# Kernel-weight hi/lo preparation in the first chunk: smaller steps, spread over the units, with staging buffers moved to the MLP activations

A Trainium2 kernel in raw Bass, reviewed for correctness before it was run.

## The reference

~~~python
import numpy as np
import jax
import jax.numpy as jnp
def _softmax(x, axis=-1):
    return jax.nn.softmax(x, axis=axis)
def _gelu(x):
    return jax.nn.gelu(x, approximate=True)
def _silu(x):
    return jax.nn.silu(x)
def _sigmoid(x):
    return jax.nn.sigmoid(x)
def _layernorm(x, axis=-1, eps=1e-05):
    m = jnp.mean(x, axis=axis, keepdims=True)
    v = jnp.var(x, axis=axis, keepdims=True)
    return (x - m) / jnp.sqrt(v + eps)
def _scatter_add(tgt, idx, src, axis=0):
    return tgt.at[idx].add(src)
def _segment_sum(src, seg, n):
    return jax.ops.segment_sum(src, seg, n)
kernel_name = 'mk_dlrm_tower_d1_rec_r8_52bc2c'
def setup_inputs(seed: int=0):
    np.random.seed(seed)
    _w = jnp.asarray
    def _rec_inputs():
        import jax
        import jax.numpy as jnp
        _tk = jax.random.key(seed)
        dense_ctx = jax.random.normal(jax.random.fold_in(_tk, 190), (2048, 16), jnp.float32)
        ids = jnp.stack([jax.random.randint(jax.random.fold_in(_tk, 200 + f), (2048,), 0, v, jnp.int32) for f, v in enumerate([1250, 1000, 125000, 1000, 125000, 1250, 12500, 125000, 1000, 1250, 1250, 12500, 12500, 1000, 1250, 12500, 12500, 1000, 1000, 12500, 12500, 1000, 12500, 1000, 1250, 1000, 1250, 1250, 1000, 1250, 1000, 1000])], axis=1)
        tbl_0 = 0.05 * jax.random.normal(jax.random.fold_in(_tk, 500 + 0), (1250, 64), jnp.float32)
        tbl_1 = 0.05 * jax.random.normal(jax.random.fold_in(_tk, 500 + 1), (1000, 64), jnp.float32)
        tbl_2 = 0.05 * jax.random.normal(jax.random.fold_in(_tk, 500 + 2), (125000, 64), jnp.float32)
        tbl_3 = 0.05 * jax.random.normal(jax.random.fold_in(_tk, 500 + 3), (1000, 64), jnp.float32)
        tbl_4 = 0.05 * jax.random.normal(jax.random.fold_in(_tk, 500 + 4), (125000, 64), jnp.float32)
        tbl_5 = 0.05 * jax.random.normal(jax.random.fold_in(_tk, 500 + 5), (1250, 64), jnp.float32)
        tbl_6 = 0.05 * jax.random.normal(jax.random.fold_in(_tk, 500 + 6), (12500, 64), jnp.float32)
        tbl_7 = 0.05 * jax.random.normal(jax.random.fold_in(_tk, 500 + 7), (125000, 64), jnp.float32)
        tbl_8 = 0.05 * jax.random.normal(jax.random.fold_in(_tk, 500 + 8), (1000, 64), jnp.float32)
        tbl_9 = 0.05 * jax.random.normal(jax.random.fold_in(_tk, 500 + 9), (1250, 64), jnp.float32)
        tbl_10 = 0.05 * jax.random.normal(jax.random.fold_in(_tk, 500 + 10), (1250, 64), jnp.float32)
        tbl_11 = 0.05 * jax.random.normal(jax.random.fold_in(_tk, 500 + 11), (12500, 64), jnp.float32)
        tbl_12 = 0.05 * jax.random.normal(jax.random.fold_in(_tk, 500 + 12), (12500, 64), jnp.float32)
        tbl_13 = 0.05 * jax.random.normal(jax.random.fold_in(_tk, 500 + 13), (1000, 64), jnp.float32)
        tbl_14 = 0.05 * jax.random.normal(jax.random.fold_in(_tk, 500 + 14), (1250, 64), jnp.float32)
        tbl_15 = 0.05 * jax.random.normal(jax.random.fold_in(_tk, 500 + 15), (12500, 64), jnp.float32)
        tbl_16 = 0.05 * jax.random.normal(jax.random.fold_in(_tk, 500 + 16), (12500, 64), jnp.float32)
        tbl_17 = 0.05 * jax.random.normal(jax.random.fold_in(_tk, 500 + 17), (1000, 64), jnp.float32)
        tbl_18 = 0.05 * jax.random.normal(jax.random.fold_in(_tk, 500 + 18), (1000, 64), jnp.float32)
        tbl_19 = 0.05 * jax.random.normal(jax.random.fold_in(_tk, 500 + 19), (12500, 64), jnp.float32)
        tbl_20 = 0.05 * jax.random.normal(jax.random.fold_in(_tk, 500 + 20), (12500, 64), jnp.float32)
        tbl_21 = 0.05 * jax.random.normal(jax.random.fold_in(_tk, 500 + 21), (1000, 64), jnp.float32)
        tbl_22 = 0.05 * jax.random.normal(jax.random.fold_in(_tk, 500 + 22), (12500, 64), jnp.float32)
        tbl_23 = 0.05 * jax.random.normal(jax.random.fold_in(_tk, 500 + 23), (1000, 64), jnp.float32)
        tbl_24 = 0.05 * jax.random.normal(jax.random.fold_in(_tk, 500 + 24), (1250, 64), jnp.float32)
        tbl_25 = 0.05 * jax.random.normal(jax.random.fold_in(_tk, 500 + 25), (1000, 64), jnp.float32)
        tbl_26 = 0.05 * jax.random.normal(jax.random.fold_in(_tk, 500 + 26), (1250, 64), jnp.float32)
        tbl_27 = 0.05 * jax.random.normal(jax.random.fold_in(_tk, 500 + 27), (1250, 64), jnp.float32)
        tbl_28 = 0.05 * jax.random.normal(jax.random.fold_in(_tk, 500 + 28), (1000, 64), jnp.float32)
        tbl_29 = 0.05 * jax.random.normal(jax.random.fold_in(_tk, 500 + 29), (1250, 64), jnp.float32)
        tbl_30 = 0.05 * jax.random.normal(jax.random.fold_in(_tk, 500 + 30), (1000, 64), jnp.float32)
        tbl_31 = 0.05 * jax.random.normal(jax.random.fold_in(_tk, 500 + 31), (1000, 64), jnp.float32)
        _rk = jax.random.fold_in(_tk, 7)
        W_top1 = 0.0428746 * jax.random.normal(jax.random.fold_in(_tk, 801), (544, 512), jnp.float32)
        W_top2 = 0.0441942 * jax.random.normal(jax.random.fold_in(_tk, 802), (512, 256), jnp.float32)
        W_top3 = 0.0625 * jax.random.normal(jax.random.fold_in(_tk, 803), (256, 1), jnp.float32)
        b_top1 = jnp.zeros((512,), jnp.float32)
        b_top2 = jnp.zeros((256,), jnp.float32)
        return (dense_ctx, ids, tbl_0, tbl_1, tbl_2, tbl_3, tbl_4, tbl_5, tbl_6, tbl_7, tbl_8, tbl_9, tbl_10, tbl_11, tbl_12, tbl_13, tbl_14, tbl_15, tbl_16, tbl_17, tbl_18, tbl_19, tbl_20, tbl_21, tbl_22, tbl_23, tbl_24, tbl_25, tbl_26, tbl_27, tbl_28, tbl_29, tbl_30, tbl_31, W_top1, b_top1, W_top2, b_top2, W_top3)
    dense_ctx, ids, tbl_0, tbl_1, tbl_2, tbl_3, tbl_4, tbl_5, tbl_6, tbl_7, tbl_8, tbl_9, tbl_10, tbl_11, tbl_12, tbl_13, tbl_14, tbl_15, tbl_16, tbl_17, tbl_18, tbl_19, tbl_20, tbl_21, tbl_22, tbl_23, tbl_24, tbl_25, tbl_26, tbl_27, tbl_28, tbl_29, tbl_30, tbl_31, W_top1, b_top1, W_top2, b_top2, W_top3 = _rec_inputs()
    def _L0_rec_setup():
        import jax, jax.numpy as jnp
        import numpy as np
        B, F, D = (512, 32, 64)
        II, JJ = np.triu_indices(F, k=1)
        P = II.shape[0]
        key = jax.random.key(seed)
        kx, kk = jax.random.split(key)
        x = jax.random.normal(kx, (B, F, D), dtype=jnp.float32)
        kernels = jax.random.normal(kk, (P, D, D), dtype=jnp.float32) * 0.001
        return {'x': x, 'kernels': kernels}
    _L0_rec_all = _L0_rec_setup()
    _L0_rec_in = {k: v for k, v in _L0_rec_all.items() if k in ('kernels',)}
    del _L0_rec_all
    return {'dense_ctx': dense_ctx, 'ids': ids, 'tbl_0': tbl_0, 'tbl_1': tbl_1, 'tbl_2': tbl_2, 'tbl_3': tbl_3, 'tbl_4': tbl_4, 'tbl_5': tbl_5, 'tbl_6': tbl_6, 'tbl_7': tbl_7, 'tbl_8': tbl_8, 'tbl_9': tbl_9, 'tbl_10': tbl_10, 'tbl_11': tbl_11, 'tbl_12': tbl_12, 'tbl_13': tbl_13, 'tbl_14': tbl_14, 'tbl_15': tbl_15, 'tbl_16': tbl_16, 'tbl_17': tbl_17, 'tbl_18': tbl_18, 'tbl_19': tbl_19, 'tbl_20': tbl_20, 'tbl_21': tbl_21, 'tbl_22': tbl_22, 'tbl_23': tbl_23, 'tbl_24': tbl_24, 'tbl_25': tbl_25, 'tbl_26': tbl_26, 'tbl_27': tbl_27, 'tbl_28': tbl_28, 'tbl_29': tbl_29, 'tbl_30': tbl_30, 'tbl_31': tbl_31, 'W_top1': W_top1, 'b_top1': b_top1, 'W_top2': W_top2, 'b_top2': b_top2, 'W_top3': W_top3, 'L0_rec_kernels': _L0_rec_in['kernels']}
def reference(dense_ctx, ids, tbl_0, tbl_1, tbl_2, tbl_3, tbl_4, tbl_5, tbl_6, tbl_7, tbl_8, tbl_9, tbl_10, tbl_11, tbl_12, tbl_13, tbl_14, tbl_15, tbl_16, tbl_17, tbl_18, tbl_19, tbl_20, tbl_21, tbl_22, tbl_23, tbl_24, tbl_25, tbl_26, tbl_27, tbl_28, tbl_29, tbl_30, tbl_31, W_top1, b_top1, W_top2, b_top2, W_top3, L0_rec_kernels):
    import jax
    import jax.numpy as jnp
    def _L0_rec_ref(x, kernels):
        import jax, jax.numpy as jnp
        import numpy as np
        B, F, D = (512, 32, 64)
        II, JJ = np.triu_indices(F, k=1)
        P = II.shape[0]
        z = jnp.sum(x, axis=-1)
        xi = x[:, II, :]
        xj = x[:, JJ, :]
        outer = jnp.einsum('bpd,pde,bpe->bp', xi, kernels, xj)
        return jnp.concatenate([z, outer], axis=1)
    e = jnp.stack([tbl_0[ids[:, 0]], tbl_1[ids[:, 1]], tbl_2[ids[:, 2]], tbl_3[ids[:, 3]], tbl_4[ids[:, 4]], tbl_5[ids[:, 5]], tbl_6[ids[:, 6]], tbl_7[ids[:, 7]], tbl_8[ids[:, 8]], tbl_9[ids[:, 9]], tbl_10[ids[:, 10]], tbl_11[ids[:, 11]], tbl_12[ids[:, 12]], tbl_13[ids[:, 13]], tbl_14[ids[:, 14]], tbl_15[ids[:, 15]], tbl_16[ids[:, 16]], tbl_17[ids[:, 17]], tbl_18[ids[:, 18]], tbl_19[ids[:, 19]], tbl_20[ids[:, 20]], tbl_21[ids[:, 21]], tbl_22[ids[:, 22]], tbl_23[ids[:, 23]], tbl_24[ids[:, 24]], tbl_25[ids[:, 25]], tbl_26[ids[:, 26]], tbl_27[ids[:, 27]], tbl_28[ids[:, 28]], tbl_29[ids[:, 29]], tbl_30[ids[:, 30]], tbl_31[ids[:, 31]]], axis=1)
    z = _L0_rec_ref(e, L0_rec_kernels)
    z = z.reshape(z.shape[0], -1)
    h = jnp.concatenate([z, dense_ctx], axis=1)
    h = jnp.maximum(h @ W_top1 + b_top1, 0.0)
    h = jnp.maximum(h @ W_top2 + b_top2, 0.0)
    y = h @ W_top3
    return y
_drawn_inputs = setup_inputs
def setup_inputs(seed=0):
    import zlib
    import numpy as np
    out = dict(_drawn_inputs(seed))
    spreads = {'b_top1': (0.0, 0.1), 'b_top2': (0.0, 0.1)}
    factors = {'L0_rec_kernels': 64.0}
    for name, (base, spread) in spreads.items():
        noise = np.random.default_rng([zlib.crc32(name.encode()), seed]).standard_normal(out[name].shape)
        drawn = base * np.exp(spread * noise) if base else spread * noise
        out[name] = jnp.asarray(drawn.astype(out[name].dtype))
    for name, factor in factors.items():
        out[name] = (out[name] * factor).astype(out[name].dtype)
    return out
~~~

## The kernel before

This version passed the check below.

~~~python
from contextlib import ExitStack
import concourse.bass as bass
from concourse import mybir
ALU = mybir.AluOpType
ACT = mybir.ActivationFunctionType
F32 = mybir.dt.float32
F32R = mybir.dt.float32r
I32 = mybir.dt.int32
P = 128
FEATURES = 32
D = 64
BATCH = 2048
DENSE = 16
H1 = 512
H2 = 256
CHUNK = 512
CHUNKS = BATCH // CHUNK
TILES = CHUNK // P
ROWS = FEATURES // 2
UNITS = [(m, a) for m in range(ROWS) for a in range(m + 1)]
NU = len(UNITS)
NB = NU // 2
LEFT = FEATURES - 1
KGROUPS = sum(2 * m + 1 for m in range(ROWS))
KBLOCK = 4
KBLOCKS = KGROUPS // KBLOCK
KCOLS = KBLOCK * P
KSLOTS = 4
GSLOTS = 4
XSLOTS = 4
TSLOTS = 3
PSLOTS = 4
ZGROUPS = 64
ZBANKS = -(-2 * NU // ZGROUPS)
Z_LAST_ROWS = 2 * (2 * NU % ZGROUPS) // 4
PAIR_PAD = 32
def unit_at(m, a):
    return m * (m + 1) // 2 + a
def k_groups(u):
    m, a = UNITS[u]
    return [m * m + 2 * a] if a == m else [m * m + 2 * a, m * m + 2 * a + 1]
K_LAST_UNIT = [next(u for u in range(NU) if KBLOCK * b + KBLOCK - 1 in k_groups(u)) for b in range(KBLOCKS)]
MLP_STEPS = ("h1 first", "h1 second", "h2", "y")
MLP_AT = {0: "h1 first", 2: "h1 second", 6: "h2", 9: "y"}
def chunk_order(first):
    order = [("turn", 0)] if first else [("turn", 0), ("turn", 1)]
    for u, (m, a) in enumerate(UNITS):
        if first:
            turn = m + 1 if a == max(0, m - 3) else ROWS
        else:
            turn = m + 2 if a == 0 else ROWS
            if u in MLP_AT:
                order.append(("mlp", MLP_AT[u]))
        if turn < ROWS:
            order.append(("turn", turn))
        order.append(("unit", u))
        if u % 2 == 1 and u >= 3:
            order.append(("sum", (u - 3) // 2))
    return order + [("sum", NB - 1), ("dense", 0)]
def psum_slots(first):
    users = [e for e in chunk_order(first) if e[0] in ("unit", "mlp")]
    return {e: (n % TSLOTS, users[n - TSLOTS] if n >= TSLOTS else None) for n, e in enumerate(users)}
PREP_BLOCKS = 4
PREP_STEPS = KBLOCKS // PREP_BLOCKS
PREP_COLS = PREP_BLOCKS * KCOLS // 2
PREP_HEAD = 3
PREP_FEATURE = LEFT - 8
def prep_steps(n, what):
    if what == "head":
        return range(PREP_HEAD)
    return [PREP_HEAD + n] if what == "unit" and PREP_HEAD + n < PREP_STEPS else []
def wait(eng, sem, c, per_chunk, n):
    if isinstance(c, int) and c * per_chunk + n <= 0:
        return
    eng.wait_ge(sem, c * per_chunk + n)
def program(nc, ids, dense, tables, kg, w1, w2, columns, y):
    ctx = ExitStack()
    with ctx:
        def sb(name, shape, dt=F32):
            return ctx.enter_context(nc.sbuf_tensor(name, shape, dt))
        def sem(name):
            return ctx.enter_context(nc.semaphore(name))
        x_hi = sb("x_hi", [P, LEFT, CHUNK], F32R)
        x_lo = sb("x_lo", [P, LEFT, CHUNK], F32R)
        x_pair = sb("x_pair", [P, XSLOTS, CHUNK])
        x_rows = sb("x_rows", [P, GSLOTS, TILES, 2 * D])
        k_ring = sb("k_ring", [P, KSLOTS, KCOLS], F32R)
        product = sb("product", [P, PSLOTS, 2, CHUNK])
        w1_sb = sb("w1_sb", [P, ZBANKS, H1])
        w2_sb = sb("w2_sb", [P, H1 // P, H2])
        columns_sb = sb("columns_sb", [P, H1 // P + 2 * (H2 // P)])
        b1_sb, b2_sb, w3_sb = columns_sb[:, 0:4], columns_sb[:, 4:6], columns_sb[:, 6:8]
        z_sb = sb("z_sb", [P, ZBANKS, CHUNK])
        h1_sb = sb("h1_sb", [P, H1 // P, CHUNK])
        h2_sb = sb("h2_sb", [P, H2 // P, CHUNK])
        ident = sb("ident", [P, P])
        selector = sb("selector", [P, 62])
        ids_sb = sb("ids_sb", [P, FEATURES * TILES], I32)
        dense_sb = sb("dense_sb", [P, TILES, PAIR_PAD])
        k_raw = z_sb[:, 0:4, :].rearrange("p (s h) n -> p s (h n)", s=2)
        k_hi = x_hi[:, PREP_FEATURE:PREP_FEATURE + 4, :].rearrange("p (s h) n -> p s (h n)", s=2)
        k_lo = x_hi[:, PREP_FEATURE + 4:PREP_FEATURE + 8, :].rearrange("p (s h) n -> p s (h n)", s=2)
        y_sb = h1_sb[0:1, 0, :]
        ps_t = ctx.enter_context(nc.psum_tensor("ps_t", [P, 2 * TSLOTS, CHUNK], F32))
        ps_z = ctx.enter_context(nc.psum_tensor("ps_z", [P, CHUNK], F32))
        ps_x = ctx.enter_context(nc.psum_tensor("ps_x", [P, CHUNK], F32))
        k_store = nc.dram_tensor("k_store", (P, KGROUPS * P), F32, kind="Internal").ap()
        weights_in = sem("weights_in")
        ones_set = sem("ones_set")
        consts_set = sem("consts_set")
        selector_set = sem("selector_set")
        ids_in = sem("ids_in")
        dense_in = sem("dense_in")
        gathered = [sem(f"gathered{s}") for s in range(GSLOTS)]
        may_gather = sem("may_gather")
        turned = sem("turned")
        hi_ready = sem("hi_ready")
        lo_ready = sem("lo_ready")
        x_ready = sem("x_ready")
        pair_ready = sem("pair_ready")
        k_raw_in = [sem(f"k_raw_in{s}") for s in range(2)]
        k_hi_ready = sem("k_hi_ready")
        k_split = sem("k_split")
        k_stored = [sem(f"k_stored{s}") for s in range(2)]
        k_loaded = [sem(f"k_loaded{s}") for s in range(KSLOTS)]
        t_ready = sem("t_ready")
        product_ready = sem("product_ready")
        sums_done = sem("sums_done")
        dense_free = sem("dense_free")
        z_copied = sem("z_copied")
        h1_summed = sem("h1_summed")
        h1_ready = sem("h1_ready")
        h2_summed = sem("h2_summed")
        h2_ready = sem("h2_ready")
        y_summed = sem("y_summed")
        y_ready = sem("y_ready")
        y_stored = sem("y_stored")
        WEIGHTS = 3 * 16
        STORES = 4 * 16
        block = ctx.enter_context(nc.Block())
        @block.sync
        def _(sp):
            sp.dma_start(w1_sb[:], w1.rearrange("(k p) n -> p k n", p=P)).then_inc(weights_in, 16)
            sp.dma_start(w2_sb[:], w2.rearrange("(k p) n -> p k n", p=P)).then_inc(weights_in, 16)
            sp.dma_start(columns_sb[:], columns).then_inc(weights_in, 16)
            def load_k(c, b):
                if b >= KSLOTS:
                    wait(sp, t_ready, c, NU, K_LAST_UNIT[b - KSLOTS] + 1)
                elif not isinstance(c, int):
                    wait(sp, t_ready, c - 1, NU, K_LAST_UNIT[KBLOCKS + b - KSLOTS] + 1)
                sp.dma_start(k_ring[:, b % KSLOTS, :].bitcast(F32),
                             k_store[:, b * KCOLS:(b + 1) * KCOLS]).then_inc(k_loaded[b % KSLOTS], 16)
            for b in range(KBLOCKS):
                s = b // PREP_BLOCKS
                sp.wait_ge(k_stored[s % 2], STORES * (s // 2 + 1))
                load_k(0, b)
            with sp.Fori(1, CHUNKS) as c:
                for b in range(KBLOCKS):
                    load_k(c, b)
        @block.gpsimd
        def _(pool):
            nc.gpsimd.memset(ident[:], 1.0).then_inc(ones_set, 1)
            pool.wait_ge(ones_set, 1)
            nc.gpsimd.affine_select(out=ident[:], in_=ident[:], compare_op=ALU.is_equal, fill=0.0, base=0,
                                    pattern=[[-1, P]], channel_multiplier=1).then_inc(consts_set, 1)
            pool.wait_ge(consts_set, 1)
            with pool.Fori(0, CHUNKS) as c:
                pool.dma_start(ids_sb[:], ids[bass.ds(c * P, P), :]).then_inc(ids_in, 16)
                pool.wait_ge(ids_in, c * 16 + 16)
                pool.sem_inc(may_gather, 1)
                for m in range(ROWS):
                    if m >= GSLOTS:
                        pool.wait_ge(turned, c * ROWS + m - GSLOTS + 1)
                        pool.sem_inc(may_gather, 1)
                    for f in (2 * m, 2 * m + 1):
                        for t in range(TILES):
                            n = f * TILES + t
                            at = (f % 2) * D
                            nc.gpsimd.indirect_dma_start(
                                x_rows[:, m % GSLOTS, t, at:at + D], None, tables[f],
                                bass.IndirectOffsetOnAxis(ap=ids_sb[:, n:n + 1], axis=0),
                            ).then_inc(gathered[m % GSLOTS], 16)
                pool.wait_ge(dense_free, c + 1)
                pool.dma_start(dense_sb[:, :, Z_LAST_ROWS:Z_LAST_ROWS + DENSE],
                               dense[bass.ds(c * P, P), :].rearrange("p (t k) -> p t k", k=DENSE),
                               ).then_inc(dense_in, 16)
                pool.wait_ge(turned, c * ROWS + ROWS)
        def chunk_tensor(pe, c, first):
            slots = psum_slots(first)
            def turn(m):
                uses = ROWS // GSLOTS
                wait(pe, gathered[m % GSLOTS], c, 32 * TILES * uses, 32 * TILES * (m // GSLOTS + 1))
                wait(pe, pair_ready, c, ROWS, m)
                for t in range(TILES):
                    ins = pe.transpose(ps_x[:, t * P:(t + 1) * P], x_rows[:, m % GSLOTS, t, :], ident[:])
                ins.then_inc(turned, 1)
            def slot_free(user):
                slot, before = slots[user]
                if before is None:
                    wait(pe, product_ready, c, NU, 0)
                elif before[0] == "unit":
                    wait(pe, product_ready, c, NU, before[1] + 1)
                elif before[1] == "h1 first":
                    wait(pe, h1_ready, c, H1 // P, 2 - H1 // P)
                elif before[1] == "h1 second":
                    wait(pe, h1_ready, c, H1 // P, 0)
                elif before[1] == "h2":
                    wait(pe, h2_ready, c, H2 // P, 0)
                else:
                    wait(pe, y_ready, c, 1, 0)
                return slot
            def stage1(u):
                m, a = UNITS[u]
                slot = slot_free(("unit", u))
                if a == m:
                    wait(pe, x_ready, c, LEFT, 2 * m + 1)
                elif a == m - 1:
                    wait(pe, x_ready, c, LEFT, 2 * m)
                for g, k in enumerate(k_groups(u)):
                    b, at = divmod(k, KBLOCK)
                    if at == 0:
                        wait(pe, k_loaded[b % KSLOTS], c, 16 * (KBLOCKS // KSLOTS),
                             16 * (b // KSLOTS + 1))
                    weights = k_ring[:, b % KSLOTS, at * P:(at + 1) * P]
                    bank = ps_t[:, 2 * slot + g, :]
                    pe.matmul(bank, weights, x_hi[:, 2 * a + g, :], start=True, stop=False)
                    ins = pe.matmul(bank, weights, x_lo[:, 2 * a + g, :], start=False, stop=True)
                ins.then_inc(t_ready, 1)
            def stage2(n):
                wait(pe, product_ready, c, NU, 2 * n + 2)
                bank, at = divmod(4 * n, ZGROUPS)
                if at == 0:
                    wait(pe, z_copied, c, ZBANKS, bank)
                pair = at // 4
                for k in range(4):
                    u, g = 2 * n + k // 2, k % 2
                    m, a = UNITS[u]
                    moving = x_pair[:, m % XSLOTS, :] if a == m and g == 1 else product[:, u % PSLOTS, g, :]
                    ins = pe.matmul(ps_z[32 * k:32 * k + 32, :], selector[:, 30 - 2 * pair:62 - 2 * pair],
                                    moving, start=(pair == 0),
                                    stop=(pair == ZGROUPS // 4 - 1 or (n == NB - 1 and k > 0)))
                ins.then_inc(sums_done, 1)
            def add_dense():
                wait(pe, dense_in, c, 16, 16)
                for t in range(TILES):
                    ins = pe.matmul(ps_z[0:32, t * P:(t + 1) * P], dense_sb[:, t, :], ident[:],
                                    start=False, stop=(t == TILES - 1))
                ins.then_inc(dense_free, 1)
            for what, n in chunk_order(first):
                if what == "turn":
                    turn(n)
                elif what == "unit":
                    stage1(n)
                elif what == "sum":
                    stage2(n)
                elif what == "mlp":
                    mlp_tensor(pe, c - 1, n, slot_free((what, n)))
                else:
                    add_dense()
        def mlp_tensor(pe, c, step, slot):
            if step in ("h1 first", "h1 second"):
                for bank in range(2):
                    n = bank + 2 * (step == "h1 second")
                    for k in range(ZBANKS):
                        if n == 0:
                            wait(pe, z_copied, c, ZBANKS, k + 1)
                        ins = pe.matmul(ps_t[:, 2 * slot + bank, :], w1_sb[:, k, n * P:(n + 1) * P],
                                        z_sb[:, k, :], start=(k == 0), stop=(k == ZBANKS - 1))
                    ins.then_inc(h1_summed, 1)
            elif step == "h2":
                for n in range(H2 // P):
                    for k in range(H1 // P):
                        if n == 0:
                            wait(pe, h1_ready, c, H1 // P, k + 1)
                        ins = pe.matmul(ps_t[:, 2 * slot + n, :], w2_sb[:, k, n * P:(n + 1) * P],
                                        h1_sb[:, k, :], start=(k == 0), stop=(k == H1 // P - 1))
                    ins.then_inc(h2_summed, 1)
            else:
                for k in range(H2 // P):
                    wait(pe, h2_ready, c, H2 // P, k + 1)
                    ins = pe.matmul(ps_t[0:1, 2 * slot, :], w3_sb[:, k:k + 1], h2_sb[:, k, :],
                                    start=(k == 0), stop=(k == H2 // P - 1))
                ins.then_inc(y_summed, 1)
        @block.tensor
        def _(pe):
            pe.wait_ge(consts_set, 1)
            pe.wait_ge(selector_set, 3)
            chunk_tensor(pe, 0, True)
            pe.wait_ge(weights_in, WEIGHTS)
            with pe.Fori(1, CHUNKS) as c:
                chunk_tensor(pe, c, False)
            pe.wait_ge(product_ready, CHUNKS * NU)
            for slot, step in enumerate(MLP_STEPS):
                if slot >= TSLOTS:
                    pe.wait_ge(h1_ready, CHUNKS * (H1 // P))
                mlp_tensor(pe, CHUNKS - 1, step, slot % TSLOTS)
        def chunk_vector(dve, c, first):
            slots = psum_slots(first)
            def split_x(m):
                for f in range(2 * m, min(2 * m + 2, LEFT)):
                    lanes = slice((f % 2) * D, (f % 2) * D + D)
                    wait(dve, hi_ready, c, LEFT, f + 1)
                    dve.tensor_tensor(x_lo[lanes, f, :], x_pair[lanes, m % XSLOTS, :], x_hi[lanes, f, :],
                                      ALU.subtract).then_inc(lo_ready, 1)
            def split_k(s):
                dve.wait_ge(k_hi_ready, s + 1)
                dve.tensor_tensor(k_lo[:, s % 2, :], k_raw[:, s % 2, :], k_hi[:, s % 2, :],
                                  ALU.subtract).then_inc(k_split, 1)
            def multiply(u):
                m, a = UNITS[u]
                wait(dve, t_ready, c, NU, u + 1)
                if a == 0:
                    wait(dve, pair_ready, c, ROWS, m + 1)
                if u >= PSLOTS:
                    wait(dve, sums_done, c, NB, (u - PSLOTS) // 2 + 1)
                elif u == 0 and not first:
                    wait(dve, sums_done, c, NB, 0)
                slot = 2 * slots[("unit", u)][0]
                right = x_pair[:, m % XSLOTS, :]
                if a == m:
                    ins = dve.tensor_tensor(product[:, u % PSLOTS, 0, :], ps_t[:, slot, :], right, ALU.mult)
                else:
                    ins = dve.tensor_tensor(product[:, u % PSLOTS, :, :], ps_t[:, slot:slot + 2, :],
                                            x_pair[:, m % XSLOTS:m % XSLOTS + 1, :].to_broadcast([P, 2, CHUNK]),
                                            ALU.mult)
                ins.then_inc(product_ready, 1)
            turned_pairs = []
            for what, n in [("head", 0)] + chunk_order(first):
                if what == "unit":
                    while turned_pairs and turned_pairs[0] <= UNITS[n][0]:
                        split_x(turned_pairs.pop(0))
                    multiply(n)
                if what in ("unit", "mlp"):
                    while turned_pairs:
                        split_x(turned_pairs.pop(0))
                if what == "turn":
                    turned_pairs.append(n)
                if first:
                    for s in prep_steps(n, what):
                        split_k(s)
        @block.vector
        def _(dve):
            dve.memset(selector[:], 0.0).then_inc(selector_set, 1)
            dve.memset(dense_sb[:], 0.0).then_inc(dense_free, 1)
            dve.wait_ge(selector_set, 1)
            dve.memset(selector[0:D, 30:31], 1.0).then_inc(selector_set, 1)
            dve.memset(selector[D:P, 31:32], 1.0).then_inc(selector_set, 1)
            chunk_vector(dve, 0, True)
            with dve.Fori(1, CHUNKS) as c:
                chunk_vector(dve, c, False)
        def chunk_scalar(act, c, first):
            slots = psum_slots(first)
            def copy_x(m):
                wait(act, turned, c, ROWS, m + 1)
                if first and m == PREP_FEATURE // 2:
                    for s in range(2):
                        act.wait_ge(k_stored[s], STORES * (PREP_STEPS // 2))
                if m >= XSLOTS:
                    last = unit_at(m - XSLOTS, m - XSLOTS)
                    wait(act, product_ready, c, NU, last + 1)
                    wait(act, sums_done, c, NB, last // 2 + 1)
                elif m == 0 and not first:
                    wait(act, product_ready, c, NU, 0)
                    wait(act, sums_done, c, NB, 0)
                pair = x_pair[:, m % XSLOTS, :]
                act.copy(pair, ps_x[:]).then_inc(pair_ready, 1)
                wait(act, pair_ready, c, ROWS, m + 1)
                features = range(2 * m, min(2 * m + 2, LEFT))
                own = [slice((f % 2) * D, (f % 2) * D + D) for f in features]
                other = [slice((1 - f % 2) * D, (1 - f % 2) * D + D) for f in features]
                for f, lanes in zip(features, own):
                    act.copy(x_hi[lanes, f, :], pair[lanes, :]).then_inc(hi_ready, 1)
                for f, lanes, far in zip(features, own, other):
                    act.copy(x_hi[far, f, :], pair[lanes, :])
                for f, lanes, far in zip(features, own, other):
                    wait(act, lo_ready, c, LEFT, f + 1)
                    act.copy(x_lo[far, f, :], x_lo[lanes, f, :]).then_inc(x_ready, 1)
            def load_raw_k(s):
                if s >= 2:
                    act.wait_ge(k_split, s - 1)
                for half in range(2):
                    at = (2 * s + half) * PREP_COLS
                    act.dma_start(k_raw[half * D:half * D + D, s % 2, :],
                                  kg[:, at:at + PREP_COLS]).then_inc(k_raw_in[s % 2], 16)
            def store_k(s):
                act.wait_ge(k_split, s + 1)
                for half in range(2):
                    at = (2 * s + half) * PREP_COLS
                    for row, part in ((0, k_hi), (D, k_lo)):
                        act.dma_start(k_store[row:row + D, at:at + PREP_COLS],
                                      part[half * D:half * D + D, s % 2, :].bitcast(F32),
                                      ).then_inc(k_stored[s % 2], 16)
            def round_k(s):
                act.wait_ge(k_raw_in[s % 2], 32 * (s // 2 + 1))
                if s >= 2:
                    act.wait_ge(k_stored[s % 2], STORES * (s // 2))
                act.copy(k_hi[:, s % 2, :], k_raw[:, s % 2, :]).then_inc(k_hi_ready, 1)
                if s >= 1:
                    store_k(s - 1)
                if s + 1 < PREP_STEPS and s >= 1:
                    load_raw_k(s + 1)
                if s == PREP_STEPS - 1:
                    store_k(s)
            def copy_z(k):
                if k < ZBANKS - 1:
                    wait(act, sums_done, c, NB, (k + 1) * ZGROUPS // 4)
                else:
                    wait(act, dense_free, c, 1, 2)
                act.copy(z_sb[:, k, :], ps_z[:]).then_inc(z_copied, 1)
            if first:
                load_raw_k(0)
                load_raw_k(1)
            for what, n in [("head", 0)] + chunk_order(first):
                if first:
                    for s in prep_steps(n, what):
                        round_k(s)
                if what == "turn":
                    copy_x(n)
                elif what == "sum" and (n + 1) % (ZGROUPS // 4) == 0:
                    copy_z((n + 1) // (ZGROUPS // 4) - 1)
                elif what == "mlp":
                    mlp_scalar(act, c - 1, n, slots[(what, n)][0])
                elif what == "dense":
                    copy_z(ZBANKS - 1)
                    if not first:
                        wait(act, y_stored, c, 16, 0)
        def mlp_scalar(act, c, step, slot):
            if step in ("h1 first", "h1 second"):
                for bank in range(2):
                    n = bank + 2 * (step == "h1 second")
                    wait(act, h1_summed, c, H1 // P, n + 1)
                    act.activation(h1_sb[:, n, :], ps_t[:, 2 * slot + bank, :], ACT.Relu,
                                   bias=b1_sb[:, n:n + 1]).then_inc(h1_ready, 1)
            elif step == "h2":
                for n in range(H2 // P):
                    wait(act, h2_summed, c, H2 // P, n + 1)
                    act.activation(h2_sb[:, n, :], ps_t[:, 2 * slot + n, :], ACT.Relu,
                                   bias=b2_sb[:, n:n + 1]).then_inc(h2_ready, 1)
            else:
                wait(act, y_summed, c, 1, 1)
                act.copy(y_sb, ps_t[0:1, 2 * slot, :]).then_inc(y_ready, 1)
                wait(act, y_ready, c, 1, 1)
                act.dma_start(y[:, bass.ds(c * CHUNK, CHUNK)], y_sb).then_inc(y_stored, 16)
        @block.scalar
        def _(act):
            chunk_scalar(act, 0, True)
            act.wait_ge(weights_in, WEIGHTS)
            with act.Fori(1, CHUNKS) as c:
                chunk_scalar(act, c, False)
            for slot, step in enumerate(MLP_STEPS):
                mlp_scalar(act, CHUNKS - 1, step, slot % TSLOTS)
            act.wait_ge(y_stored, 16 * CHUNKS)
def pair_index(i, j):
    return i * (FEATURES - 1) - i * (i - 1) // 2 + j - i - 1
def kernel(**inputs):
    import numpy as np
    import concourse.bacc as bacc
    from concourse.bass_utils import run_bass_kernel_spmd
    k = np.asarray(inputs["L0_rec_kernels"])
    kg = np.zeros((D, KGROUPS, 2, D), k.dtype)
    w1 = np.asarray(inputs["W_top1"])
    w1_rows = np.zeros((ZBANKS * P, H1), w1.dtype)
    for u, (m, a) in enumerate(UNITS):
        for g in range(2):
            n = 2 * u + g
            row = (n // ZGROUPS) * P + (n % 4) * 32 + 2 * ((n % ZGROUPS) // 4)
            for half in range(2):
                i, j = 2 * a + g, 2 * m + half
                if a == m and g == 1:
                    w1_rows[row + half] = w1[j]
                elif i < j:
                    kg[:, k_groups(u)[g], half] = k[pair_index(i, j)]
                    w1_rows[row + half] = w1[FEATURES + pair_index(i, j)]
    dense_row = (ZBANKS - 1) * P + Z_LAST_ROWS
    w1_rows[dense_row:dense_row + DENSE] = w1[-DENSE:]
    ids = np.asarray(inputs["ids"]).reshape(CHUNKS, TILES, P, FEATURES).transpose(0, 2, 3, 1)
    dense = np.asarray(inputs["dense_ctx"]).reshape(CHUNKS, TILES, P, DENSE).transpose(0, 2, 1, 3)
    columns = np.concatenate([np.asarray(inputs[n]).reshape(-1, P) for n in ("b_top1", "b_top2", "W_top3")]).T
    arrays = {
        "ids": np.ascontiguousarray(ids).reshape(CHUNKS * P, FEATURES * TILES),
        "dense": np.ascontiguousarray(dense).reshape(CHUNKS * P, TILES * DENSE),
        "kg": kg.reshape(D, KGROUPS * P),
        "w1": w1_rows,
        "w2": np.asarray(inputs["W_top2"]),
        "columns": np.ascontiguousarray(columns),
    }
    for f in range(FEATURES):
        arrays[f"tbl_{f}"] = np.asarray(inputs[f"tbl_{f}"])
    nc = bacc.Bacc("TRN2", target_bir_lowering=False, num_devices=1)
    ap = {n: nc.dram_tensor(n, v.shape, mybir.dt.from_np(v.dtype), kind="ExternalInput").ap()
          for n, v in arrays.items()}
    y = nc.dram_tensor("y", (1, BATCH), F32, kind="ExternalOutput").ap()
    program(nc, ap["ids"], ap["dense"], [ap[f"tbl_{f}"] for f in range(FEATURES)], ap["kg"],
            ap["w1"], ap["w2"], ap["columns"], y)
    result = run_bass_kernel_spmd(nc, [arrays], core_ids=[0])
    return result.results[0]["y"].reshape(BATCH, 1)
~~~

## The change

The first chunk splits the pair kernels into a rounded float32r part and a remainder and stores both in `k_store`. This version halves a step to two key blocks and starts each step twelve units before the unit that first needs it, instead of rushing all steps through the first units. Staging moves from `z_sb` and the tail of `x_hi` to `h1_sb` and `h2_sb`, which stay idle until the first MLP runs in chunk 1. The wait for the last stores moves accordingly, from `copy_x` to just before the scalar engine's loop.

~~~diff
--- before.py
+++ after.py
@@ -59,17 +59,16 @@
     return order + [("sum", NB - 1), ("dense", 0)]
 def psum_slots(first):
     users = [e for e in chunk_order(first) if e[0] in ("unit", "mlp")]
     return {e: (n % TSLOTS, users[n - TSLOTS] if n >= TSLOTS else None) for n, e in enumerate(users)}
-PREP_BLOCKS = 4
+K_FIRST_UNIT = [next(u for u in range(NU) if KBLOCK * b in k_groups(u)) for b in range(KBLOCKS)]
+PREP_BLOCKS = 2
 PREP_STEPS = KBLOCKS // PREP_BLOCKS
 PREP_COLS = PREP_BLOCKS * KCOLS // 2
-PREP_HEAD = 3
-PREP_FEATURE = LEFT - 8
-def prep_steps(n, what):
-    if what == "head":
-        return range(PREP_HEAD)
-    return [PREP_HEAD + n] if what == "unit" and PREP_HEAD + n < PREP_STEPS else []
+PREP_LEAD = 12
+def prep_steps(what, n):
+    at = [K_FIRST_UNIT[PREP_BLOCKS * s] - PREP_LEAD for s in range(PREP_STEPS)]
+    return [s for s in range(PREP_STEPS) if (what == "head" and at[s] < 0) or (what == "unit" and at[s] == n)]
 def wait(eng, sem, c, per_chunk, n):
     if isinstance(c, int) and c * per_chunk + n <= 0:
         return
     eng.wait_ge(sem, c * per_chunk + n)
@@ -96,11 +95,11 @@
         ident = sb("ident", [P, P])
         selector = sb("selector", [P, 62])
         ids_sb = sb("ids_sb", [P, FEATURES * TILES], I32)
         dense_sb = sb("dense_sb", [P, TILES, PAIR_PAD])
-        k_raw = z_sb[:, 0:4, :].rearrange("p (s h) n -> p s (h n)", s=2)
-        k_hi = x_hi[:, PREP_FEATURE:PREP_FEATURE + 4, :].rearrange("p (s h) n -> p s (h n)", s=2)
-        k_lo = x_hi[:, PREP_FEATURE + 4:PREP_FEATURE + 8, :].rearrange("p (s h) n -> p s (h n)", s=2)
+        k_raw = h1_sb[:, 0:2, :]
+        k_hi = h1_sb[:, 2:4, :].bitcast(F32R)
+        k_lo = h2_sb[:, 0:2, :].bitcast(F32R)
         y_sb = h1_sb[0:1, 0, :]
         ps_t = ctx.enter_context(nc.psum_tensor("ps_t", [P, 2 * TSLOTS, CHUNK], F32))
         ps_z = ctx.enter_context(nc.psum_tensor("ps_z", [P, CHUNK], F32))
         ps_x = ctx.enter_context(nc.psum_tensor("ps_x", [P, CHUNK], F32))
@@ -335,9 +334,9 @@
                         split_x(turned_pairs.pop(0))
                 if what == "turn":
                     turned_pairs.append(n)
                 if first:
-                    for s in prep_steps(n, what):
+                    for s in prep_steps(what, n):
                         split_k(s)
         @block.vector
         def _(dve):
             dve.memset(selector[:], 0.0).then_inc(selector_set, 1)
@@ -351,11 +350,8 @@
         def chunk_scalar(act, c, first):
             slots = psum_slots(first)
             def copy_x(m):
                 wait(act, turned, c, ROWS, m + 1)
-                if first and m == PREP_FEATURE // 2:
-                    for s in range(2):
-                        act.wait_ge(k_stored[s], STORES * (PREP_STEPS // 2))
                 if m >= XSLOTS:
                     last = unit_at(m - XSLOTS, m - XSLOTS)
                     wait(act, product_ready, c, NU, last + 1)
                     wait(act, sums_done, c, NB, last // 2 + 1)
@@ -411,9 +407,9 @@
                 load_raw_k(0)
                 load_raw_k(1)
             for what, n in [("head", 0)] + chunk_order(first):
                 if first:
-                    for s in prep_steps(n, what):
+                    for s in prep_steps(what, n):
                         round_k(s)
                 if what == "turn":
                     copy_x(n)
                 elif what == "sum" and (n + 1) % (ZGROUPS // 4) == 0:
@@ -444,8 +440,10 @@
         @block.scalar
         def _(act):
             chunk_scalar(act, 0, True)
             act.wait_ge(weights_in, WEIGHTS)
+            for s in range(2):
+                act.wait_ge(k_stored[s], STORES * (PREP_STEPS // 2))
             with act.Fori(1, CHUNKS) as c:
                 chunk_scalar(act, c, False)
             for slot, step in enumerate(MLP_STEPS):
                 mlp_scalar(act, CHUNKS - 1, step, slot % TSLOTS)
~~~

## The check

The check is the build for the chip, then a run in the instruction-level simulator with its race detector on. The run must end, and the outputs must be finite and agree with the reference within bounds. The ways it can end:

A. it passes
B. a data race: two accesses to the same memory (SBUF, PSUM or DRAM) that nothing orders, a PSUM bank conflict among them
C. a semaphore race: a wait that different increments can meet, or an increment or clear that is not ordered with a wait and can change what the wait sees
D. deadlock or hang: instructions wait on each other for ever, whether the build finds the cycle, the simulator stops, or the run times out
E. NaN or inf turns up in an output or on the way
F. wrong values: finite, but they differ from the reference by more than the check allows
G. a read of memory that was never written or still holds another tile's data, or an access out of bounds
H. the build refuses the kernel: no space, an operand or instruction that the hardware rules do not allow, or a check of the builder such as low-precision accumulation
I. the chip stops the program with an error

## The review, before the run

**Geometry.** `KGROUPS` = 256 and `KBLOCKS` = 64, so `PREP_STEPS` = 32 and `PREP_COLS` = 512. Step s covers columns 1024s to 1024s+1023, which are blocks 2s and 2s+1. This agrees with `s = b // PREP_BLOCKS` on sync. `k_raw`, `k_hi` and `k_lo` are each [128, 2, 512]. They fit in `h1_sb[:, 0:2]`, `h1_sb[:, 2:4]` and `h2_sb[:, 0:2]` and do not overlap. Every byte of a slot is loaded before it is read.

**Schedule.** `K_FIRST_UNIT[2s]` runs 0, 5, 10, 14, 18, 23, 27, 31, 36, … 123, 127, 131. Steps 0 to 2 therefore fall in the head. The rest sit at units 2, 6, 11, 15, 19, 24, … 111, 115, 119, all distinct and below 136. ACT and DVE both call `prep_steps(what, n)` with the new argument order, so each step runs exactly once on each engine.

**Deadlock (least trusted place).** `store_k(s)` is issued only in `round_k(s + 1)`.
- Consecutive first units differ by at most 5, so the store of step s is issued by unit `K_FIRST_UNIT[2s] - 7` at the latest. PE needs it seven units later. Step 2 is stored at unit 2 and needed at unit 10.
- `store_k(s)` waits for `split_k(s)`, which DVE runs after `multiply(at[s])`. That unit belongs to about step s-3, stored long before.
- The last step stores in its own `round_k(31)` at unit 119, so ACT waits for DVE to pass `multiply(119)`. Unit 119 is (14,14), k = 224, step 28, stored at unit 111. `x_ready` 29 was given by `copy_x(14)` before unit 101. Sum 57, which frees the product slot, follows unit 117 on PE. No cycle.
- If a `turn` precedes the same unit, ACT's `copy_x` waits for `lo_ready`. DVE runs `split_x` before `split_k`, so both orders agree.
- For banks 0 to 3 `copy_z` waits only for sums no later in the same event order; the last `copy_z` waits for `dense_free`, which `add_dense` raises in the same event.

**Staging reuse.**
- `k_raw` reload: `load_raw_k(s)` waits for `k_split` ≥ s-1. DVE's split follows `k_hi_ready`, so both readers of the slot are done.
- `k_hi` rewrite: `round_k(s)` waits for `k_stored[s % 2]` ≥ 64·(s//2), so the earlier stores have finished reading.
- `k_lo` rewrite: `split_k(s)` waits for `k_hi_ready`, which follows that same store wait.
- `k_store` reads: sync waits for `STORES * (s // 2 + 1)`. Steps of one parity are never in flight together, so the count identifies its step.

**Handover to the MLP.** The first other writers of `h1_sb` and `h2_sb` are the activations in `mlp_scalar` in chunk 1. ACT first waits for both `k_stored` at 64·16 = 1024, which is 16 steps per parity with four DMAs each. This closes the DMA reads of `k_hi` and `k_lo`. ACT has also already seen `k_split` ≥ 32 and `k_raw_in` at 512, closing DVE's reads and the raw loads. PE reads `h1_sb` only after `h1_ready`, and `h2_sb` only after `h2_ready`.

**Removed wait.** The wait in `copy_x` guarded features 23 to 30 of `x_hi`. The staging no longer touches `x_hi` or `z_sb`, so nothing needs it.

**Types and numerics.** The float32r views are bitcasts between 4-byte types. ACT still writes a float32r output, and DVE still subtracts it from the raw float32. The stores bitcast back to F32 as before, so the split and `k_ring` contents are unchanged. A builder objection to the bitcast destination is the remaining small doubt.

**Resources.** No SBUF, PSUM or semaphore is added. PSUM handshakes and bank use are untouched. `y_sb` shares `h1_sb` row 0 as before and is used only from chunk 1.

Chances: A 91%, B 3%, C 1%, D 2%, E 0.5%, F 1%, G 0.5%, H 1%, I 0%.

Forecast: A

## The result

The version passed the check.

## Which parts matter

Each of these was run through the same check:

- the change without its part at lines 63 to 71 (from `PREP_BLOCKS = 4`) of the kernel before: was refused by the build ("AssertionError: in_.size() = 65536, out.size() = 32768 in_.shape = (64, 1024), out.shape = (64, 512) /   line 441, in program: @block.scalar /   line 443, in _: chunk_scalar(act, 0, True)")
- the change without its part at lines 448 to 448 (from `with act.Fori(1, CHUNKS) as c:`) of the kernel before: passed the check

## Why

**Timing of the stores.** In chunk 0, sync loads block b only after `sp.wait_ge(k_stored[s % 2], STORES * (s // 2 + 1))`, and PE uses it only after `k_loaded`. The stores must therefore never depend on a unit that needs them.

- `K_FIRST_UNIT[PREP_BLOCKS * s]` runs 0, 5, 10, 14, 18, 23, … 119, 123, 127, 131, with gaps of at most 5.
- Steps 0 and 1 are stored in the head, before unit 0. For steps 2 to 30, with `PREP_LEAD = 12`, `round_k(s + 1)` issues `store_k(s)` at least seven units before PE needs step s.
- From step 3 on, `split_k(s)` comes after `multiply(at[s])` on DVE. By that unit the newest step PE has needed is at most s-3, whose store stands earlier on ACT.
- Step 31 stores itself at unit 119, which needs no step newer than 28, and PE needs step 31 at 131.

A lead of 0 would deadlock at the start (not run). DVE's `multiply(0)` would stand before `split_k(0)`. It would wait for unit 0 on PE, which waits through `k_loaded` and `k_stored` for that later split.

**Why the staging had to move.** Steps now run until unit 119, but `copy_z(0)` writes `z_sb` after sum 15, an event just after unit 33. Raw kernels left in the first banks of `z_sb` would collide with z (not run).

The old wait in `copy_x` would also fail with this schedule (not run). It stood at `copy_x(11)`, an event before unit 62, and asked for every store. ACT would wait there for stores that come later in its own code.

**Reuse of the two slots.**
- `k_raw`: `act.wait_ge(k_split, s - 1)` comes before the reload, and the split follows ACT's own copy.
- `k_hi`: `act.wait_ge(k_stored[s % 2], STORES * (s // 2))` comes before the rewrite.
- `k_lo`: DVE waits for `k_hi_ready`, which follows that same wait.

Same-parity stores are thus never in flight together, so a count of 64 per step names its step.

**Handover to the MLP.** `mlp_scalar` overwrites `h1_sb` and `h2_sb` in chunk 1. The new wait asks both `k_stored` semaphores for 64·16 = 1024, but the run without it passed. Another chain already orders the two:

1. Sync waits for 1024 on each semaphore, at steps 30 and 31, before loading the last blocks.
2. PE waits for the `k_loaded` of every block in chunk 0.
3. PE reaches `h1_summed` for chunk 0 only after that, in chunk 1.
4. ACT's activation waits for `h1_summed`. The h2 activations come later on the same path.

ACT has itself waited for the last `k_raw_in` and `k_split`. The added wait is a direct statement of an order that the chain gives.

**Sizes.** The run that put back the old constants and the old `prep_steps` was refused: `in_.shape = (64, 1024), out.shape = (64, 512)`. These are the shapes of `load_raw_k`: `kg[:, at:at + PREP_COLS]` with `PREP_COLS` = 1024 against a 512-column slot. The smaller step and the smaller staging tensors belong together.

**Not settled.** No run removed the staging move, the dropped `copy_x` wait or the slot waits one at a time, and none tried another lead. Nothing shows whether the spread is faster.

## On a chip

The page "DMA: Bandwidth & Descriptors" of the Trainium skill says that DMAs on one queue are not ordered and that only the full semaphore count shows the data has landed. The code waits for full counts between the writes and reads of `k_store` and of the staging slots, so that rule is met. Whether float32r rounding on a chip matches the simulator, and whether the spread saves time, rests on nothing shown.

## The review in hindsight

The forecast of A was right. The deciding step was the deadlock count: from step 2 on each store is issued at least seven units before its use, and step 31's own store needs no step newer than 28. The slot checks on `k_raw`, `k_hi` and `k_lo` then closed the reuse.

One omission is in the handover. The review says of the new wait for 1024 that "This closes the DMA reads of `k_hi` and `k_lo`". That is true, but it does not say that another chain already gives the order. The run without the wait passed. The code showed why beforehand: sync asks for the same 1024 before loading blocks 60 to 63, PE waits for all `k_loaded`, and the activation waits for `h1_summed`.

"PE needs it seven units later" is also loose. Seven is the minimum for steps 2 to 30, and the review's own example of step 2 gives eight. Steps 0 and 1 are stored in the head and needed at units 0 and 5.

## What to carry to other kernels

When staging memory is lent from a buffer with a later owner, follow the order from the last DMA read to the owner's first write through every engine. A wait placed at the border may only repeat a chain that already exists, as the code shows here and the run without it agrees. When a preparation step is resized, change its constants and its staging tensors together; here the build refused the mismatch on the DMA's sizes. For DMA reads and writes of the same bytes, wait for the full semaphore increment and check that no other DMA in flight can fill the count, as the Trainium skill's page "DMA: Bandwidth & Descriptors" asks.
